# A change to a kernel

A Trainium2 kernel in raw Bass. Each change is traced through the code before it is run; then its result is given, and at the end why.

## The inputs

From the reference program:

~~~python
kernel_name = 'mk_seq_preln_d2_jaxref_r8_ab8d63'
~~~

The reference program's inputs, by name, type and shape:

~~~text
L0_attn_x: float32 [1, 1024, 256]
L0_attn_Wq: float32 [256, 256]
L0_attn_Wk: float32 [256, 256]
L0_attn_Wv: float32 [256, 256]
L0_attn_Wo: float32 [256, 256]
L0_ffn_w_gate_up: float32 [2048, 256]
L0_ffn_w_down: float32 [256, 1024]
L1_attn_wq: float32 [256, 2048]
L1_attn_wk: float32 [256, 512]
L1_attn_wv: float32 [256, 512]
L1_attn_wo: float32 [2048, 256]
L1_ffn_w_fc: float32 [1024, 256]
L1_ffn_w_proj: float32 [256, 1024]
~~~

## The kernel

This version passes the check below. Parts that the changes do not touch are left out, as marked.

~~~python
from contextlib import ExitStack
import concourse.bass as bass
from concourse import mybir
F32 = mybir.dt.float32
F32R = mybir.dt.float32r
F16 = mybir.dt.float16
BF16 = mybir.dt.bfloat16
ALU = mybir.AluOpType
ACT = mybir.ActivationFunctionType
AX = mybir.AxisListType
P = 128
BANK = 512
LN_EPS = 1e-5
BIT_EPS = 1e-6
Q_B = 128.0
MASKED = -1e30
def transformer_program(nc, x_in, wq_a, wk_a, wv_a, wo_a, w_gate_up, w_down,
                        wq_b, wk_b, wv_b, wo_b, w_fc, w_proj, cos_in, sin_in, out):
    T, C = x_in.shape[1], x_in.shape[2]
    NT = T // P
    KC = C // P
    F = w_down.shape[1]
    NF = F // P
    HEAD = 64
    NG = wk_b.shape[1] // HEAD
    NH = wq_b.shape[1] // HEAD
    assert NH == 4 * NG and T == 1024 and C == 256 and F == 1024
    base = (nc.sbuf_base + 31) // 32 * 32
    def sb(name, kb, shape, dt):
        return nc.alloc_sbuf_tensor_at(name, [P] + shape, dt, offset=base + int(kb * 1024))
    x = sb("x", 0, [NT, C], F32)
    xnT_hi = sb("xnT_hi", 8, [KC, T], F32R)
# ... lines 33 to 64 left out
    above = sb("above", 202, [2 * F], F16)
    tern = sb("tern", 56, [2, 2 * F], F16)
    fcT = sb("fcT", 96.5, [NF, KC, P], F16)
    pjT = sb("pjT", 100.5, [KC, NF, P], F16)
    rope_nat = sb("rope_nat", 34, [T], F32)
    cs = sb("cs", 38, [NT, P], F32)
    wv_nat = sb("wv_nat", 42, [KC, NG * HEAD], F32)
    wv_diag = sb("wv_diag", 54, [P], F32)
    wv_hi = sb("wv_hi", 46, [KC, NG * HEAD], F32R)
    wv_lo = sb("wv_lo", 50, [KC, NG * HEAD], F32R)
    v_hi = sb("v_hi", 80, [NT, NG, HEAD + 1], F16)
    v_lo = sb("v_lo", 88.25, [NT, NG * HEAD], F16)
    KQ = 5 * HEAD
    wkq_hi = sb("wkq_hi", 64.5, [KC, KQ], F32R)
    wkq_lo = sb("wkq_lo", 67, [KC, KQ], F32R)
    wo_nat = sb("wo_nat", 69.5, [2, C], F32)
    wo_hi = sb("wo_hi", 71.5, [2, C], F32R)
    wo_lo = sb("wo_lo", 73.5, [2, C], F32R)
    wkq_nat = sb("wkq_nat", 75.5, [KC, KQ], F32)
    t_cos = [sb(f"t_cos{b}", 35 + 1.25 * b, [5, HEAD], F32) for b in range(2)]
    t_sin = [sb(f"t_sin{b}", 124 + 1.25 * b, [5, HEAD], F32) for b in range(2)]
    roped = sb("roped", 112, [NT, 3 * P], F32)
    k_hi = [sb(f"k_hi{b}", 138 + 8 * b, [T], F32R) for b in range(2)]
    k_lo = [sb(f"k_lo{b}", 142 + 8 * b, [T], F32R) for b in range(2)]
    q_hi = [sb(f"q_hi{p}", 154 + 8 * p, [T], F32R) for p in range(2)]
    q_lo = [sb(f"q_lo{p}", 158 + 8 * p, [T], F32R) for p in range(2)]
    probs = [sb(f"probs{b}", 42 + 9 * b, [18 * P], F32) for b in range(2)]
    p16_hi = [sb(f"p16_hi{b}", 186 + 9 * b, [18 * P], F16) for b in range(2)]
    p16_lo = [sb(f"p16_lo{b}", 190.5 + 9 * b, [18 * P], F16) for b in range(2)]
    pT_hi = [sb(f"pT_hi{b}", kb, [18, P], F16) for b, kb in enumerate((26, 30.5, 104.5))]
    pT_lo = [sb(f"pT_lo{b}", kb, [18, P], F16) for b, kb in enumerate((60, 128, 132.5))]
    o32 = [sb(f"o32{b}", kb, [4, HEAD], F32) for b, kb in enumerate((109.5, 110.5, 78, 79))]
    oT_hi = sb("oT_hi", 170, [2, T], F32R)
    oT_lo = sb("oT_lo", 178, [2, T], F32R)
    scratch = [sb(f"scratch{b}", 139 + 0.5 * b, [P], F32) for b in range(5)]
    y = sb("y", 26, [NT, C], F32)
# ... lines 101 to 107 left out
    bit = sb("bit", 164, [11, NT], F32)
    def col(i, n=1):
        return small[:, i:i + n]
    neg_half = col(0)
    abs_sum = col(1, 2)
    gam = col(3, 2)
    thr = col(5, 2)
    nthr = col(7, 2)
    ngam = col(9, 2)
    wv_max = col(11)
    v_inv = col(13)
    v_scale = col(14)
    wv_all = col(15)
    nmax = small[:, 28:36]
    s_nmax = col(20, 2)
    s_scaled = col(22, 2)
    s_sum = col(24, 2)
    s_rec = col(26, 2)
    lrec = small[:, 44:52].rearrange("p (s u) -> p s u", s=2)
    def mean_of(st, i):
        return moments[:, st, 2 * i:2 * i + 1]
    with ExitStack() as ctx:
        PS = ctx.enter_context(nc.psum_tensor("PS", [P, 8 * BANK], F32))
        def bank(b, n=1):
            return PS[:, b * BANK:(b + n) * BANK]
        def two_chunks(b):
            return bank(b, 2).rearrange("p (m n) -> p m n", m=2)[:, :, 0:C]
        def sem(name):
            return ctx.enter_context(nc.semaphore(name))
# ... lines 137 to 169 left out
        above_done, tern_done = sem("above_done"), sem("tern_done")
        ternT_landed = sem("ternT_landed")
        wv_max_done, wv_all_done, v_scale_done = sem("wv_max_done"), sem("wv_all_done"), sem("v_scale_done")
        wv_diag_done, wv_spread_done = sem("wv_diag_done"), sem("wv_spread_done")
        wv_hi_done, wv_lo_done = sem("wv_hi_done"), sem("wv_lo_done")
        v_done, v_hi_done, v_lo_done = sem("v_done"), sem("v_hi_done"), sem("v_lo_done")
        csT_done, cs_kept = sem("csT_done"), sem("cs_kept")
        wkq_hi_done, wkq_split = sem("wkq_hi_done"), sem("wkq_split")
        wo_hi_done, wo_split = sem("wo_hi_done"), sem("wo_split")
        roped_raw, rope_mul, rope_added = sem("roped_raw"), sem("rope_mul"), sem("rope_added")
        qkT_done, qk_hi_done, qk_lo_done = sem("qkT_done"), sem("qk_hi_done"), sem("qk_lo_done")
        scores_done, nmax_done, exp_done = sem("scores_done"), sem("nmax_done"), sem("exp_done")
        p_hi_done, p_lo_done = sem("p_hi_done"), sem("p_lo_done")
# ... lines 183 to 196 left out
        def rows(w):
            return w.rearrange("(c p) n -> p c n", p=P)
        STEPS = 8 * NG
        PV_LAG = 3
        def of_step(G):
            g, n = G // 8, G % 8
            return g, n, n // 4, n % 4
        def blocks(G, part):
            r = G % 4
            return 4 - r if part else 5 + r
        def q_tile(G, part):
            return blocks(G, part) - 1
        def part_cols(G, part):
            n = 2 * blocks(G, 0)
            return slice(n, 18) if part else slice(0, n)
        JOBS = {0: ("q1t0", "q1t1", "r0"), 1: ("r1", "r2", "ot2"), 2: ("r3", "r4", ""), 3: ("ot3", "r5", "r6"),
                4: ("kt0", "wo0", "r7"), 5: ("", "wo1", "kt1"), 6: ("q0t0", "wo2", "q0t1"), 7: ("ot0", "wo3", "ot1")}
        def owner(G, name):
            g = G // 8
            if name[:2] == "wo" or name in ("ot2", "ot3"):
                return g - 1
            return g if name[:2] in ("ot", "q1") else g + 1
        def job(G, slot):
            if not 0 <= G < STEPS:
                return ""
            name = JOBS[G % 8][slot]
            return name if name and 0 <= owner(G, name) < NG else ""
        RING = []
        for G in range(STEPS):
            RING += [(G, job(G, 0))] if job(G, 0) else []
            RING += [(G, "pv")] if G >= PV_LAG else []
            RING += [(G, job(G, slot)) for slot in (1, 2) if job(G, slot)]
        RING += [(STEPS, "pv"), (STEPS + 1, "pv"), (STEPS + 1, "ot2"), (STEPS + 2, "pv"), (STEPS + 2, "ot3")]
        def side_bank(G, name):
            return 6 + RING.index((G, name)) % 2
        def qk_index(G, name):
            gg = owner(G, name)
            return {"q1t": 4 + 6 * gg, "kt": 6 * gg, "q0t": 2 + 6 * gg}[name[:-1]] + int(name[-1])
        HALVES = [slice(0, BANK), slice(BANK, 2 * BANK)]
        V_BANK = [0, 1, 6, 7, 0, 1, 2, 3]
        SCORE_BANK = ((0, 2), (4, 5))
        Q_SCALE = HEAD ** -0.5
        def both_heads(part):
            first, second = SCORE_BANK[part]
            return bank(first, 2 * (second - first)).rearrange("p (a n) -> p a n", a=2)
        def o_cols(oT, m):
            o = oT[:, m // 2, :]
            if m % 2:
                return o.rearrange("p (a n) -> p a n", a=4)[:, 0::3, :]
            return o[:, 2 * P:6 * P].rearrange("p (a n) -> p a n", a=2)
        block = ctx.enter_context(nc.Block())
        @block.sync
        def _(sp):
# ... lines 250 to 264 left out
            def load_wkq(g):
                sp.dma_start(wkq_nat[:, :, 0:HEAD], rows(wk_b)[:, :, g * HEAD:(g + 1) * HEAD]).then_inc(wkq_landed, 16)
                sp.dma_start(wkq_nat[:, :, HEAD:KQ],
                             rows(wq_b)[:, :, 4 * g * HEAD:4 * (g + 1) * HEAD]).then_inc(wkq_landed, 16)
            def load_wo(g):
                sp.dma_start(wo_nat[:], wo_b[2 * g * P:2 * (g + 1) * P, :].rearrange("(c p) n -> p c n", p=P))\
                  .then_inc(wo_landed, 16)
# ... lines 272 to 274 left out
            sp.dma_start(fcT[:].rearrange("p b q n -> p (b q) n"), tern[:, 0, :], transpose=True)\
              .then_inc(ternT_landed, 16)
            sp.dma_start(pjT[:].rearrange("p c i n -> p (c i) n"), tern[:, 1, :], transpose=True)\
              .then_inc(ternT_landed, 16)
            sp.wait_ge(wkq_split, 1)
            load_wkq(1)
            sp.wait_ge(ternT_landed, 32)
            def transpose_hi(G):
                sp.wait_ge(p_hi_done, 2 * G + 2)
                sp.dma_start(pT_hi[G % 3][:], p16_hi[G % 2][:], transpose=True).then_inc(pT_hi_landed[G % 3], 16)
            def transpose_lo(G):
                sp.wait_ge(p_lo_done, 2 * G + 2)
                sp.dma_start(pT_lo[G % 3][:], p16_lo[G % 2][:], transpose=True).then_inc(pT_lo_landed[G % 3], 16)
# ... lines 288 to 317 left out
            def rstd_pair(st, j, eps):
                v = moments[:, st, 4 * j + 1:4 * j + 4:2]
                pool.wait_ge(moments_done, st * NT + 2 * j + 2)
                nc.gpsimd.tensor_scalar(v, v, eps, None, ALU.add).then_inc(var_eps_done, 1)
                pool.wait_ge(var_eps_done, 4 * st + j + 1)
                nc.gpsimd.tensor_tensor(v, v, neg_half.broadcast_to([P, 2]), ALU.pow).then_inc(rstd_done, 1)
# ... lines 324 to 347 left out
            def rstd(st, i, eps):
                v = moments[:, st, 2 * i + 1:2 * i + 2]
                pool.wait_ge(moments_done, st * NT + i + 1)
                nc.gpsimd.tensor_scalar(v, v, eps, None, ALU.add).then_inc(var_eps_done, 1)
                pool.wait_ge(var_eps_done, (st - 1) * NT + i + 1)
                nc.gpsimd.tensor_tensor(v, v, neg_half, ALU.pow).then_inc(rstd_done, 1)
            def h_low(n):
                pool.wait_ge(h_hi_done, n + 1)
                nc.gpsimd.tensor_tensor(hT_lo[:, n, :], h32[:, n % 3, :], hT_hi[:, n, :].bitcast(F32),
                                        ALU.subtract).then_inc(h_lo_done, 1)
# ... lines 358 to 361 left out
            def split_wkq_low(g):
                pool.wait_ge(wkq_hi_done, g + 1)
                nc.gpsimd.tensor_tensor(wkq_lo[:], wkq_nat[:], wkq_hi[:].bitcast(F32),
                                        ALU.subtract).then_inc(wkq_split, 1)
            def split_wo_low(g):
                pool.wait_ge(wo_hi_done, g + 1)
                nc.gpsimd.tensor_tensor(wo_lo[:], wo_nat[:], wo_hi[:].bitcast(F32), ALU.subtract).then_inc(wo_split, 1)
            def rope_add(r):
                t, b = r % NT, r % 2
                pool.wait_ge(rope_mul, r + 1)
                both = [P, 2, HEAD]
                nc.gpsimd.tensor_tensor(roped[:, t, 0:P].rearrange("p (h d) -> p h d", h=2),
                                        t_cos[b][:, 0:1, :].broadcast_to(both),
                                        t_sin[b][:, 0:1, :].broadcast_to(both), ALU.add)
                nc.gpsimd.tensor_tensor(roped[:, t, P:3 * P], t_cos[b][:, 1:5, :].rearrange("p h d -> p (h d)"),
                                        t_sin[b][:, 1:5, :].rearrange("p h d -> p (h d)"),
                                        ALU.add).then_inc(rope_added, 1)
            def p_low(G, part):
                sl = part_cols(G, part)
                cols = slice(sl.start * P, sl.stop * P)
                pool.wait_ge(p_hi_done, 2 * G + part + 1)
                if G >= 2 and part == 0:
                    pool.wait_ge(pT_lo_landed[(G - 2) % 3], 16 * ((G - 2) // 3 + 1))
                nc.gpsimd.tensor_tensor(p16_lo[G % 2][:, cols], probs[G % 2][:, cols], p16_hi[G % 2][:, cols],
                                        ALU.subtract).then_inc(p_lo_done, 1)
# ... lines 387 to 410 left out
            def z_mean(t):
                pool.wait_ge(gelu_done, t + 1)
                nc.gpsimd.tensor_scalar(bit[:, 9, t:t + 1], bit[:, 8, t:t + 1], -1.0 / F, None,
                                        ALU.mult).then_inc(z_mean_done, 1)
            def z_rstd(t):
                v = bit[:, 10, t:t + 1]
                pool.wait_ge(z_squares_done, t + 1)
                nc.gpsimd.tensor_scalar(v, v, 1.0 / F, BIT_EPS, ALU.mult, ALU.add).then_inc(z_var_done, 1)
                pool.wait_ge(z_var_done, t + 1)
                nc.gpsimd.tensor_tensor(v, v, neg_half, ALU.pow).then_inc(z_rstd_done, 1)
# ... lines 421 to 426 left out
        def _(act):
            def x_high(st, hf, c, b):
                act.wait_ge(xT_done, 4 * st + 2 * hf + c + 1)
                dst = (yT_hi if st == 3 else xnT_hi)[:, c, hf * BANK:(hf + 1) * BANK]
                nc.scalar.copy(dst, bank(b)).then_inc(xT_hi_done, 1)
            def w_high(k):
                act.wait_ge(wT_done, k + 1)
                dst = wguT_hi[:, k % 2, (k // 2) * BANK:(k // 2 + 1) * BANK] if k < 8 else wdnT_hi[:, 2 * (k - 8):2 * (k - 7), :]
                src = bank(4 + k % 4) if k < 8 else bank(4 + k % 4).rearrange("p (i n) -> p i n", i=2)
                nc.scalar.copy(dst, src).then_inc(wT_hi_done, 1)
# ... lines 437 to 445 left out
            for m in range(KC):
                act.wait_ge(soft_dve, 2)
                nc.scalar.activation(attn_a[:, m, :], bank(m)[:, 0:C], ACT.Exp,
                                     bias=s_scaled[:, m:m + 1], scale=8 ** -0.5,
                                     accum_out=s_sum[:, m:m + 1]).then_inc(soft_act, 1)
            x_high(0, 1, 1, 7)
            for k in range(3):
# ... lines 453 to 459 left out
            for k in range(5, 8):
                w_high(k)
            nc.scalar.activation(col(61), s_sum[:, 0:1], ACT.Silu)
            for c in range(KC):
                x_high(1, 0, c, 4 + c)
# ... lines 465 to 488 left out
            def split_wkq_high(g):
                act.wait_ge(wkq_landed, 32 * (g + 1))
                if g:
                    act.wait_ge(roped_raw, NT * g)
                nc.scalar.copy(wkq_hi[:], wkq_nat[:]).then_inc(wkq_hi_done, 1)
            def split_wo_high(g):
                act.wait_ge(wo_landed, 16 * (g + 1))
                if g:
                    act.wait_ge(x_added, 8 + 4 * g)
                nc.scalar.copy(wo_hi[:], wo_nat[:]).then_inc(wo_hi_done, 1)
            def v_high(t):
                act.wait_ge(v_done, t + 1)
                act.wait_ge(v_scale_done, 3)
                nc.scalar.activation(v_hi[:, t, :, 0:HEAD], bank(V_BANK[t]).rearrange("p (g d) -> p g d", g=NG),
                                     ACT.Copy, scale=v_scale).then_inc(v_hi_done, 1)
            def qk_high(which, par, half, b, index):
                act.wait_ge(qkT_done, index + 1)
                if which == "k":
                    nc.scalar.copy(k_hi[par][:, HALVES[half]], bank(b)).then_inc(qk_hi_done, 1)
                else:
                    nc.scalar.mul(q_hi[par][:, HALVES[half]], bank(b), Q_SCALE).then_inc(qk_hi_done, 1)
            def oT_high(gg, m, b):
                act.wait_ge(oT_done, 4 * gg + m + 1)
                nc.scalar.copy(o_cols(oT_hi, m), bank(b).rearrange("p (a n) -> p a n", a=2)).then_inc(oT_hi_done, 1)
            def side(G, slot):
                name = job(G, slot)
                if name[:2] in ("q1", "q0"):
                    qk_high("q", int(name[1]), int(name[-1]), side_bank(G, name), qk_index(G, name))
                elif name[:2] == "kt":
                    qk_high("k", owner(G, name) % 2, int(name[-1]), side_bank(G, name), qk_index(G, name))
                elif name[:2] == "ot":
                    oT_high(owner(G, name), int(name[-1]), side_bank(G, name))
            def exp_unit(G, u):
                part, a = u // 2, u % 2
                w = blocks(G, part) * P
                start = part_cols(G, part).start * P + a * w
                act.wait_ge(nmax_done, 2 * G + part + 1)
                if G >= 2 and u == 0:
                    act.wait_ge(p_lo_done, 2 * (G - 2) + 2)
                src = SCORE_BANK[part][a] * BANK
                nc.scalar.activation(probs[G % 2][:, start:start + w], PS[:, src:src + w], ACT.Exp,
                                     bias=nmax[:, 4 * (G % 2) + u:4 * (G % 2) + u + 1]).then_inc(exp_done, 1)
            def p_high(G, part):
                sl = part_cols(G, part)
                cols = slice(sl.start * P, sl.stop * P)
                act.wait_ge(exp_done, 4 * G + 2 * part + 2)
                if G >= 2 and part == 0:
                    act.wait_ge(pT_hi_landed[(G - 2) % 3], 16 * ((G - 2) // 3 + 1))
                nc.scalar.copy(p16_hi[G % 2][:, cols], probs[G % 2][:, cols]).then_inc(p_hi_done, 1)
            split_wkq_high(0)
            for c in range(KC):
                x_high(2, 0, c, c)
            v_high(0)
            v_high(1)
            for c in range(KC):
                x_high(2, 1, c, 2 + c)
            for t in range(2, NT):
                v_high(t)
            qk_high("k", 0, 0, 4, 0)
            qk_high("q", 0, 0, 6, 1)
            qk_high("k", 0, 1, 5, 2)
            qk_high("q", 0, 1, 7, 3)
            split_wkq_high(1)
            for G in range(STEPS):
                g, n, p, r = of_step(G)
                side(G, 0)
                if G:
                    p_high(G - 1, 1)
                exp_unit(G, 0)
                exp_unit(G, 1)
                side(G, 1)
                exp_unit(G, 2)
                exp_unit(G, 3)
# ... lines 562 to 571 left out
            def z_high(t):
                act.wait_ge(zT_done, t + 1)
                nc.scalar.copy(zT_hi[:, t % 2], bank(4, 2).rearrange("p (i n) -> p i n", i=NF)).then_inc(zT_hi_done, 1)
            def gelu_of(t):
                act.wait_ge(fc_done, t + 1)
                if t >= 2:
                    act.wait_ge(z_squares_done, t - 1)
                nc.scalar.activation(gelu[:, t % 2, :], bank(2 * (t % 2), 2), ACT.Gelu, scale=bit[:, 3, t:t + 1],
                                     accum_out=bit[:, 8, t:t + 1]).then_inc(gelu_done, 1)
            def centre(t):
                act.wait_ge(z_mean_done, t + 1)
                if t >= 2:
                    act.wait_ge(zT_done, t - 1)
                nc.scalar.activation(z[:, t % 2, :], gelu[:, t % 2, :], ACT.Identity,
                                     bias=bit[:, 9, t:t + 1]).then_inc(z_centred, 1)
            def squares(t):
                if t:
                    act.wait_ge(z_squares_done, t)
                nc.scalar.activation(square[:], gelu[:, t % 2, :], ACT.Square, bias=bit[:, 9, t:t + 1],
                                     accum_out=bit[:, 10, t:t + 1]).then_inc(z_squares_done, 1)
# ... lines 592 to 607 left out
        def _(dve):
            def tile_moments(st, i):
                nc.vector.bn_stats(stats[:, 6 * i:6 * i + 6], x[:, i, :]).then_inc(stats_done, 1)
                dve.wait_ge(stats_done, st * NT + i + 1)
                nc.vector.bn_aggr(moments[:, st, 2 * i:2 * i + 2], stats[:, 6 * i:6 * i + 6]).then_inc(moments_done, 1)
            def normalise(st, i):
                dve.wait_ge(rstd_done, 4 * st + i // 2 + 1 if st < 2 else NT + i + 1)
                nc.vector.tensor_scalar(xn[:, i, :], x[:, i, :], mean_of(st, i), moments[:, st, 2 * i + 1:2 * i + 2],
                                        ALU.subtract, ALU.mult).then_inc(xn_done, 1)
            def x_low(st, hf, c, b):
                dve.wait_ge(xT_hi_done, 4 * st + 2 * hf + c + 1)
                sl = slice(hf * BANK, (hf + 1) * BANK)
                nc.vector.tensor_tensor(xnT_lo[:, c, sl], bank(b), xnT_hi[:, c, sl].bitcast(F32),
                                        ALU.subtract).then_inc(xT_lo_done, 1)
# ... lines 622 to 630 left out
            def w_low(k):
                dve.wait_ge(wT_hi_done, k + 1)
                if k < 8:
                    sl = slice((k // 2) * BANK, (k // 2 + 1) * BANK)
                    nc.vector.tensor_tensor(wguT_lo[:, k % 2, sl], bank(4 + k % 4), wguT_hi[:, k % 2, sl].bitcast(F32),
                                            ALU.subtract).then_inc(wT_lo_done, 1)
                else:
                    sl = slice(2 * (k - 8), 2 * (k - 7))
                    nc.vector.tensor_tensor(wdnT_lo[:, sl, :], bank(4 + k % 4).rearrange("p (i n) -> p i n", i=2),
                                            wdnT_hi[:, sl, :].bitcast(F32), ALU.subtract).then_inc(wT_lo_done, 1)
# ... lines 641 to 652 left out
            dve.wait_ge(soft_act, 2)
            nc.vector.reciprocal(s_rec, s_sum).then_inc(soft_dve, 1)
            dve.wait_ge(soft_dve, 3)
            for m in range(KC):
# ... lines 657 to 670 left out
            def add_pair(j, b, count):
                nc.vector.tensor_tensor(x[:, 2 * j:2 * j + 2, :], bank(b).rearrange("p (t n) -> p t n", t=2),
                                        x[:, 2 * j:2 * j + 2, :], ALU.add).then_inc(x_added, 1)
                dve.wait_ge(x_added, count)
            def mixed_add(j):
                dve.wait_ge(mixed_done, j + 1)
                add_pair(j, j, j + 1)
            def mixed_moments(j):
                tile_moments(1, 2 * j)
                tile_moments(1, 2 * j + 1)
            def mixed_pair(j):
                mixed_add(j)
                mixed_moments(j)
# ... lines 684 to 696 left out
            def h_tile(n):
                dve.wait_ge(silu_done, n + 1)
                if n >= 3:
                    dve.wait_ge(h_lo_done, n - 2)
                nc.vector.tensor_tensor(h32[:, n % 3, :], silu[:, n % 2, :], bank(2 * (n % 2) + 1),
                                        ALU.mult).then_inc(h_done, 1)
                dve.wait_ge(h_done, n + 1)
                nc.vector.tensor_copy(hT_hi[:, n, :], h32[:, n % 3, :]).then_inc(h_hi_done, 1)
            def add_down(j):
                dve.wait_ge(down_done, j + 1)
                add_pair(j, 4 + j, 4 + j + 1)
            def ternary(m):
                nat = ((wfc_nat, wpj_nat)[m])[:].rearrange("p a b -> p (a b)")
                if m:
                    dve.wait_ge(tern_done, 1)
                nc.vector.tensor_scalar(above[:], nat, thr[:, m:m + 1], None, ALU.is_gt).then_inc(above_done, 1)
                dve.wait_ge(above_done, m + 1)
                nc.vector.scalar_tensor_tensor(out=tern[:, m, :], in0=nat, scalar=nthr[:, m:m + 1], in1=above[:],
                                               op0=ALU.is_lt, op1=ALU.subtract).then_inc(tern_done, 1)
            for n in range(2 * NF):
# ... lines 717 to 747 left out
                if n == 10:
                    dve.wait_ge(wv_hi_done, 1)
                    nc.vector.tensor_tensor(wv_lo[:], wv_nat[:], wv_hi[:].bitcast(F32),
                                            ALU.subtract).then_inc(wv_lo_done, 1)
                if n == 11:
# ... lines 753 to 761 left out
                if n == 15:
                    normalise(2, 1)
                    normalise(2, 2)
                    normalise(2, 3)
            def v_low(t):
                dve.wait_ge(v_hi_done, t + 1)
                nc.vector.scalar_tensor_tensor(out=v_lo[:, t, :].rearrange("p (g d) -> p g d", g=NG),
                                               in0=bank(V_BANK[t]).rearrange("p (g d) -> p g d", g=NG),
                                               scalar=v_scale, in1=v_hi[:, t, :, 0:HEAD], op0=ALU.mult,
                                               op1=ALU.subtract).then_inc(v_lo_done, 1)
            def rope_products(r, b):
                t, d = r % NT, r % 2
                dve.wait_ge(roped_raw, r + 1)
                if r >= 2:
                    dve.wait_ge(rope_added, r - 1)
                heads = [P, 5, HEAD]
                raw = bank(b)[:, 0:KQ].rearrange("p (h d) -> p h d", h=5)
                nc.vector.tensor_tensor(t_cos[d][:], raw, cs[:, t, 0:HEAD].unsqueeze(1).broadcast_to(heads), ALU.mult)
                halves = [P, 5, 2, HEAD // 2]
                turned = bank(b)[:, 0:KQ].rearrange("p (h two d) -> p h two d", h=5, two=2)[:, :, ::-1, :]
                sines = cs[:, t, HEAD:P].rearrange("p (two d) -> p two d", two=2).unsqueeze(1).broadcast_to(halves)
                nc.vector.tensor_tensor(t_sin[d][:].rearrange("p h (two d) -> p h two d", two=2), turned, sines,
                                        ALU.mult).then_inc(rope_mul, 1)
            def qk_low(which, par, half, b, index):
                dve.wait_ge(qk_hi_done, index + 1)
                if which == "k":
                    nc.vector.tensor_tensor(k_lo[par][:, HALVES[half]], bank(b), k_hi[par][:, HALVES[half]].bitcast(F32),
                                            ALU.subtract).then_inc(qk_lo_done, 1)
                else:
                    nc.vector.scalar_tensor_tensor(out=q_lo[par][:, HALVES[half]], in0=bank(b), scalar=Q_SCALE,
                                                   in1=q_hi[par][:, HALVES[half]].bitcast(F32), op0=ALU.mult,
                                                   op1=ALU.subtract).then_inc(qk_lo_done, 1)
            add_down(2)
            tile_moments(2, 4)
# ... lines 796 to 802 left out
            normalise(2, 5)
            normalise(2, 6)
            normalise(2, 7)
            dve.wait_ge(cs_kept, 1)
            rope_products(0, 4)
            rope_products(1, 5)
            v_low(0)
            v_low(1)
            rope_products(2, 4)
            rope_products(3, 5)
            for c in range(KC):
                x_low(2, 1, c, 2 + c)
            v_low(2)
            v_low(3)
            rope_products(4, 4)
            rope_products(5, 5)
            v_low(4)
            v_low(5)
            rope_products(6, 4)
            rope_products(7, 5)
            v_low(6)
            v_low(7)
            qk_low("k", 0, 0, 4, 0)
            qk_low("q", 0, 0, 6, 1)
            qk_low("k", 0, 1, 5, 2)
            qk_low("q", 0, 1, 7, 3)
            def row_max(G, part):
                first = 4 * (G % 2) + 2 * part
                dve.wait_ge(scores_done, 2 * G + part + 1)
                nc.vector.tensor_reduce(nmax[:, first:first + 2], both_heads(part)[:, :, 0:blocks(G, part) * P],
                                        AX.X, ALU.max, negate=True).then_inc(nmax_done, 1)
            def normalise_o(G, b):
                o = bank(b)[:, 0:4 * (HEAD + 1)].rearrange("p (u d) -> p u d", u=4)
                dve.wait_ge(pv_done, G + 1)
                nc.vector.reciprocal(lrec[:, G % 2, :], o[:, :, HEAD]).then_inc(recip_done, 1)
                dve.wait_ge(recip_done, G + 1)
                nc.vector.tensor_tensor(o32[G % 4][:], o[:, :, 0:HEAD],
                                        lrec[:, G % 2, :].unsqueeze(2).broadcast_to([P, 4, HEAD]),
                                        ALU.mult).then_inc(norm_done, 1)
            def oT_low(gg, m, b):
                dve.wait_ge(oT_hi_done, 4 * gg + m + 1)
                nc.vector.tensor_tensor(o_cols(oT_lo, m), bank(b).rearrange("p (a n) -> p a n", a=2),
                                        o_cols(oT_hi, m).bitcast(F32), ALU.subtract).then_inc(oT_lo_done, 1)
            def add_out(count, j, b):
                dve.wait_ge(wo_done, count)
                nc.vector.scalar_tensor_tensor(out=x[:, 2 * j:2 * j + 2, :],
                                               in0=bank(b).rearrange("p (t n) -> p t n", t=2), scalar=v_inv,
                                               in1=x[:, 2 * j:2 * j + 2, :], op0=ALU.mult,
                                               op1=ALU.add).then_inc(x_added, 1)
            def side(G, slot):
                name = job(G, slot)
                if name[:2] in ("q1", "q0"):
                    qk_low("q", int(name[1]), int(name[-1]), side_bank(G, name), qk_index(G, name))
                elif name[:2] == "kt":
                    qk_low("k", owner(G, name) % 2, int(name[-1]), side_bank(G, name), qk_index(G, name))
                elif name[:2] == "ot":
                    oT_low(owner(G, name), int(name[-1]), side_bank(G, name))
                elif name[:2] == "wo":
                    j = int(name[-1])
                    add_out(4 * owner(G, name) + j + 1, j, side_bank(G, name))
                elif name[:1] == "r":
                    rope_products(NT * owner(G, name) + int(name[-1]), side_bank(G, name))
            for G in range(STEPS):
                side(G - 1, 2)
                row_max(G, 0)
                side(G, 0)
                if G >= PV_LAG:
                    normalise_o(G - PV_LAG, side_bank(G, "pv"))
                row_max(G, 1)
                side(G, 1)
            side(STEPS - 1, 2)
            for G in range(STEPS, STEPS + PV_LAG):
                normalise_o(G - PV_LAG, side_bank(G, "pv"))
                if G == STEPS + 1:
                    oT_low(NG - 1, 2, side_bank(G, "ot2"))
                if G == STEPS + 2:
                    oT_low(NG - 1, 3, side_bank(G, "ot3"))
            ADDS = 8 + 4 * (NG - 1)
            steps = [0]
            def step(ins):
                steps[0] += 1
                ins.then_inc(bit_step, 1)
                dve.wait_ge(bit_step, steps[0])
# ... lines 886 to 905 left out
            def y_low(hf):
                for c in range(KC):
                    dve.wait_ge(xT_hi_done, 12 + 2 * hf + c + 1)
                    sl = slice(hf * BANK, (hf + 1) * BANK)
                    nc.vector.scalar_tensor_tensor(out=yT_lo[:, c, sl], in0=bank(4 + 2 * hf + c), scalar=-Q_B,
                                                   in1=yT_hi[:, c, sl], op0=ALU.max,
                                                   op1=ALU.subtract).then_inc(xT_lo_done, 1)
# ... lines 913 to 923 left out
            def z_low(t):
                dve.wait_ge(zT_hi_done, t + 1)
                nc.vector.scalar_tensor_tensor(out=zT_lo[:, t % 2], in0=bank(4, 2).rearrange("p (i n) -> p i n", i=NF),
                                               scalar=-Q_B, in1=zT_hi[:, t % 2], op0=ALU.max,
                                               op1=ALU.subtract).then_inc(zT_lo_done, 1)
            def result(t):
                dve.wait_ge(z_rstd_done, t + 1)
                step(nc.vector.tensor_scalar(bit[:, 7, t:t + 1], bit[:, 5, t:t + 1], bit[:, 10, t:t + 1],
                                             ngam[:, 1:2], ALU.mult, ALU.mult))
                dve.wait_ge(pj_done, t + 1)
                nc.vector.scalar_tensor_tensor(out=x[:, t, :], in0=bank(6 + t % 2)[:, 0:C], scalar=bit[:, 7, t:t + 1],
                                               in1=x[:, t, :], op0=ALU.mult, op1=ALU.add).then_inc(result_done, 1)
# ... lines 936 to 951 left out
        def _(pe):
            def product(dst, pairs):
                for n, (lhsT, rhs) in enumerate(pairs):
                    last = nc.tensor.matmul(dst, lhsT, rhs, start=n == 0, stop=n == len(pairs) - 1)
                return last
            def three(lhs, rhs):
                return [(lhs[0], rhs[0]), (lhs[1], rhs[0]), (lhs[0], rhs[1])]
            def x_transposes(st, hf, first_bank):
                src = y if st == 3 else xn
                for c in range(KC):
                    for q in range(4):
                        i = 4 * hf + q
                        if c == 0 and st == 1:
                            pe.wait_ge(xn_done, NT + i + 1)
                        elif c == 0 and st > 1:
                            pe.wait_ge(y_done if st == 3 else xn_done, (0 if st == 3 else st * NT) + i + 1)
                        last = nc.tensor.transpose(bank(first_bank + 2 * hf + c)[:, q * P:(q + 1) * P],
                                                   src[:, i, c * P:(c + 1) * P], identf[:])
                    last.then_inc(xT_done, 1)
# ... lines 971 to 997 left out
            def chain(dst_bank, lhs, rhs):
                for m in range(KC):
                    product(bank(dst_bank + m)[:, 0:C],
                            [(lhs[:, c, m * P:(m + 1) * P], rhs[:, c, :]) for c in range(KC)]).then_inc(chain_pe, 1)
# ... lines 1002 to 1077 left out
            for n in range(2 * NF):
                gate_up(n)
                if n == 1:
                    x_transposes(1, 1, 4)
                if 3 <= n < 7:
                    w_transposes(5 + n)
# ... lines 1084 to 1102 left out
            down(2)
            x_transposes(2, 0, 0)
            down(3)
            def rope_project(r, b):
                if r % NT == 0:
                    pe.wait_ge(wkq_split, r // NT + 1)
                tok = slice((r % NT) * P, (r % NT + 1) * P)
                product(bank(b)[:, 0:KQ], [pr for c in range(KC) for pr in
                                           three((xnT_hi[:, c, tok], xnT_lo[:, c, tok]),
                                                 (wkq_hi[:, c, :], wkq_lo[:, c, :]))]).then_inc(roped_raw, 1)
            def values(t):
                tok = slice(t * P, (t + 1) * P)
                product(bank(V_BANK[t]), [pr for c in range(KC) for pr in
                                          three((xnT_hi[:, c, tok], xnT_lo[:, c, tok]),
                                                (wv_hi[:, c, :], wv_lo[:, c, :]))]).then_inc(v_done, 1)
            def qk_transposes(which, gg, half, b):
                first = {"k": 0, "q0": P, "q1": 2 * P}[which]
                pe.wait_ge(rope_added, NT * gg + 4 * (half + 1))
                for q in range(4):
                    last = nc.tensor.transpose(bank(b)[:, q * P:(q + 1) * P], roped[:, 4 * half + q, first:first + P],
                                               identf[:])
                last.then_inc(qkT_done, 1)
            pe.wait_ge(xT_lo_done, 10)
            rope_project(0, 4)
            rope_project(1, 5)
            pe.wait_ge(wv_lo_done, 1)
            values(0)
            values(1)
            pe.wait_ge(rope_mul, 1)
            rope_project(2, 4)
            pe.wait_ge(rope_mul, 2)
            rope_project(3, 5)
            x_transposes(2, 1, 0)
            values(2)
            values(3)
            pe.wait_ge(xT_lo_done, 12)
            pe.wait_ge(rope_mul, 3)
            rope_project(4, 4)
            pe.wait_ge(rope_mul, 4)
            rope_project(5, 5)
            pe.wait_ge(v_lo_done, 2)
            values(4)
            values(5)
            pe.wait_ge(rope_mul, 5)
            rope_project(6, 4)
            pe.wait_ge(rope_mul, 6)
            rope_project(7, 5)
            values(6)
            values(7)
            pe.wait_ge(rope_mul, 7)
            qk_transposes("k", 0, 0, 4)
            pe.wait_ge(v_lo_done, 3)
            qk_transposes("q0", 0, 0, 6)
            pe.wait_ge(rope_mul, 8)
            qk_transposes("k", 0, 1, 5)
            pe.wait_ge(v_lo_done, 4)
            qk_transposes("q0", 0, 1, 7)
            pe.wait_ge(v_lo_done, NT)
            pe.wait_ge(masks_ready, 1)
            def scores(G, part):
                g, n, p, r = of_step(G)
                if n == 0 and part == 0:
                    pe.wait_ge(qk_lo_done, 6 * g + 4)
                if n == 4 and part == 0:
                    pe.wait_ge(qk_lo_done, 6 * g + 6)
                if G:
                    pe.wait_ge(exp_done, 4 * (G - 1) + 2 * part + 2)
                i, width = q_tile(G, part), blocks(G, part) * P
                rows_of = (slice(0, HEAD), slice(HEAD, P))
                q_cols = slice(i * P, (i + 1) * P)
                for c0 in range(0, width, BANK):
                    w = min(width - c0, BANK)
                    cols = slice(c0, c0 + max(w, 256))
                    dst = [bank(SCORE_BANK[part][a] + c0 // BANK)[:, 0:max(w, 256)] for a in range(2)]
                    pairs = ((q_hi[p], k_hi[g % 2]), (q_lo[p], k_hi[g % 2]), (q_hi[p], k_lo[g % 2]))
                    for m, (q, k) in enumerate(pairs):
                        if m == 2 and c0 + w == width:
                            for picked, masked in zip(pick_rows, mask_rows):
                                for a in range(2):
                                    nc.tensor.matmul(dst[a][:, w - P:w], picked[rows_of[a], :], masked[rows_of[a], :],
                                                     start=False, stop=False, skip_group_check=True)
                        for a in range(2):
                            last = nc.tensor.matmul(dst[a], q[rows_of[a], q_cols], k[rows_of[a], cols],
                                                    start=m == 0, stop=m == 2)
                last.then_inc(scores_done, 1)
            def pv(G, b):
                g, buf, turn = G // 8, G % 3, G // 3 + 1
                o = bank(b)
                first = True
                for pT, landed in ((pT_hi, pT_hi_landed), (pT_lo, pT_lo_landed)):
                    pe.wait_ge(landed[buf], 16 * turn)
                    for part in range(2):
                        n, c = blocks(G, part), part_cols(G, part).start
                        for a in range(2):
                            u = (2 * part + a) * (HEAD + 1)
                            for j in range(n):
                                p_block = pT[buf][:, c + a * n + j, :]
                                last = nc.tensor.matmul(o[:, u:u + HEAD + 1], p_block, v_hi[:, j, g, :], start=first,
                                                        stop=False, skip_group_check=True)
                                first = False
                                if pT is pT_hi:
                                    nc.tensor.matmul(o[:, u:u + HEAD], p_block, v_lo[:, j, g * HEAD:(g + 1) * HEAD],
                                                     start=False, stop=False, skip_group_check=True)
                last.then_inc(pv_done, 1)
            def o_transposes(gg, m, b):
                pe.wait_ge(norm_done, 8 * gg + 2 * m + 2)
                tiles = sorted((q_tile(G, part), G, part) for G in (8 * gg + 2 * m, 8 * gg + 2 * m + 1)
                               for part in range(2))
                for at, (i, G, part) in enumerate(tiles):
                    o = o32[G % 4][:, 2 * part:2 * part + 2, :].rearrange("p u d -> p (u d)")
                    last = nc.tensor.transpose(bank(b)[:, at * P:(at + 1) * P], o, identf[:])
                last.then_inc(oT_done, 1)
            def out_project(gg, j, b):
                pe.wait_ge(wo_split, gg + 1)
                pe.wait_ge(oT_lo_done, 4 * gg + (3 if gg == NG - 1 and j in (1, 2) else 4))
                for t in (2 * j, 2 * j + 1):
                    tok = slice(t * P, (t + 1) * P)
                    last = product(bank(b)[:, (t % 2) * C:(t % 2 + 1) * C],
                                   [pr for p in range(2) for pr in
                                    three((oT_hi[:, p, tok], oT_lo[:, p, tok]), (wo_hi[:, p, :], wo_lo[:, p, :]))])
                last.then_inc(wo_done, 1)
            def emptied(G, name):
                if name == "pv":
                    pe.wait_ge(norm_done, G - PV_LAG + 1)
                elif name[:2] == "wo":
                    pe.wait_ge(x_added, 8 + 4 * owner(G, name) + int(name[-1]) + 1)
                elif name[:2] == "ot":
                    pe.wait_ge(oT_lo_done, 4 * (owner(G, name) if G < STEPS else NG - 1) + int(name[-1]) + 1)
                elif name[:1] == "r":
                    pe.wait_ge(rope_mul, NT * owner(G, name) + int(name[-1]) + 1)
                else:
                    pe.wait_ge(qk_lo_done, qk_index(G, name) + 1)
            def side(G, name):
                if not name:
                    return
                index = RING.index((G, name))
                if index >= 2:
                    emptied(*RING[index - 2])
                b = side_bank(G, name)
                if name == "pv":
                    pv(G - PV_LAG, b)
                elif name[:2] == "wo":
                    out_project(owner(G, name), int(name[-1]), b)
                elif name[:2] == "ot":
                    o_transposes(owner(G, name) if G < STEPS else NG - 1, int(name[-1]), b)
                elif name[:1] == "r":
                    rope_project(NT * owner(G, name) + int(name[-1]), b)
                else:
                    qk_transposes(name[:-2], owner(G, name), int(name[-1]), b)
            for G in range(STEPS):
                scores(G, 0)
                scores(G, 1)
                side(G, job(G, 0))
                if G >= PV_LAG:
                    side(G, "pv")
                side(G, job(G, 1))
                side(G, job(G, 2))
            side(STEPS, "pv")
            side(STEPS + 1, "pv")
            side(STEPS + 1, "ot2")
            pe.wait_ge(exp_done, 4 * STEPS)
            out_project(NG - 1, 1, 1)
            out_project(NG - 1, 2, 2)
            side(STEPS + 2, "pv")
            side(STEPS + 2, "ot3")
            out_project(NG - 1, 0, 0)
            out_project(NG - 1, 3, 3)
            x_transposes(3, 0, 4)
            def fc(t):
                if t == 0:
                    pe.wait_ge(ternT_landed, 32)
                if t >= 2:
                    pe.wait_ge(gelu_done, t - 1)
                elif t == 1:
                    pe.wait_ge(x_added, 8 + 4 * NG)
                pe.wait_ge(xT_lo_done, 14 if t < 4 else 16)
                tok = slice(t * P, (t + 1) * P)
                for n in range(2):
# ... lines 1281 to 1284 left out
            def z_transposes(t):
                pe.wait_ge(z_done, t + 1)
                if t >= 1:
                    pe.wait_ge(zT_lo_done, t)
                for i in range(NF):
                    last = nc.tensor.transpose(bank(4, 2)[:, i * P:(i + 1) * P], z[:, t % 2, i * P:(i + 1) * P],
                                               identf[:])
                last.then_inc(zT_done, 1)
            def pj(t):
                pe.wait_ge(zT_lo_done, t + 1)
                if t == 0:
                    pe.wait_ge(xT_lo_done, 16)
                if t >= 2:
                    pe.wait_ge(result_done, t - 1)
                product(bank(6 + t % 2)[:, 0:C], [(zT[:, t % 2, i, :], pjT[:, :, i, :])
                                                  for i in range(NF) for zT in (zT_hi, zT_lo)]).then_inc(pj_done, 1)
            fc(0)
            fc(1)
            x_transposes(3, 1, 4)
            for t in range(NT):
                if t + 2 < NT:
# ... lines 1306 to 1310 left out
_INS = ["L0_attn_x", "L0_attn_Wq", "L0_attn_Wk", "L0_attn_Wv", "L0_attn_Wo", "L0_ffn_w_gate_up", "L0_ffn_w_down",
        "L1_attn_wq", "L1_attn_wk", "L1_attn_wv", "L1_attn_wo", "L1_ffn_w_fc", "L1_ffn_w_proj"]
def rope_tables(tokens, head, heads):
    import numpy as np
    freqs = (np.float32(10000.0) ** (-np.arange(0, head, 2, dtype=np.float32) / np.float32(head))).astype(np.float32)
    theta = np.outer(freqs, np.arange(tokens, dtype=np.float32)).astype(np.float32)
    cos = np.cos(theta).astype(np.float32)
    sin = np.sin(theta).astype(np.float32)
    return (np.ascontiguousarray(np.concatenate([cos, cos] * heads)),
            np.ascontiguousarray(np.concatenate([-sin, sin] * heads)))
def kernel(**inputs):
# ... lines 1322 to 1329 left out
    args = [nc.dram_tensor(n, a.shape, _mybir.dt.from_np(a.dtype), kind="ExternalInput").ap() for n, a in arrays.items()]
    out = nc.dram_tensor("out_0", (1, 1024, 256), F32, kind="ExternalOutput").ap()
# ... lines 1332 to 1335 left out
~~~

## The check

Each version is built for the chip and then run in the instruction-level simulator with its race detector on. The run must end, and the outputs must be finite and agree with the reference within bounds. A version can fail by a data race, a semaphore race, a deadlock, NaN or inf, wrong values, a read of memory that it has not written, or a refusal by the build. The simulator fills memory that was never written with NaN and refuses most reads of bytes that still belong to an earlier tile.

## Change 1, to the kernel above

~~~diff
--- before.py
+++ after.py
@@ -71,7 +71,7 @@
     wv_nat = sb("wv_nat", 42, [KC, NG * HEAD], F32)
     wv_diag = sb("wv_diag", 54, [P], F32)
     wv_hi = sb("wv_hi", 46, [KC, NG * HEAD], F32R)
-    wv_lo = sb("wv_lo", 50, [KC, NG * HEAD], F32R)
+    wv_lo = sb("wv_lo", 42, [KC, NG * HEAD], F32R)
     v_hi = sb("v_hi", 80, [NT, NG, HEAD + 1], F16)
     v_lo = sb("v_lo", 88.25, [NT, NG * HEAD], F16)
     KQ = 5 * HEAD
@@ -88,7 +88,7 @@
     k_lo = [sb(f"k_lo{b}", 142 + 8 * b, [T], F32R) for b in range(2)]
     q_hi = [sb(f"q_hi{p}", 154 + 8 * p, [T], F32R) for p in range(2)]
     q_lo = [sb(f"q_lo{p}", 158 + 8 * p, [T], F32R) for p in range(2)]
-    probs = [sb(f"probs{b}", 42 + 9 * b, [18 * P], F32) for b in range(2)]
+    probs = [sb(f"probs{b}", 51 - 9 * b, [18 * P], F32) for b in range(2)]
     p16_hi = [sb(f"p16_hi{b}", 186 + 9 * b, [18 * P], F16) for b in range(2)]
     p16_lo = [sb(f"p16_lo{b}", 190.5 + 9 * b, [18 * P], F16) for b in range(2)]
     pT_hi = [sb(f"pT_hi{b}", kb, [18, P], F16) for b, kb in enumerate((26, 30.5, 104.5))]
@@ -209,17 +209,19 @@
         def part_cols(G, part):
             n = 2 * blocks(G, 0)
             return slice(n, 18) if part else slice(0, n)
+        RAMP_JOBS = {0: ("", "v6", "v7"), 1: ("r0", "q1t0", "q1t1"), 2: ("r1", "r2", ""), 3: ("r3", "r4", ""),
+                     4: ("kt0", "r5", "r6"), 5: ("", "r7", ""), 6: ("kt1", "q0t0", "q0t1"), 7: ("ot0", "", "ot1")}
         JOBS = {0: ("q1t0", "q1t1", "r0"), 1: ("r1", "r2", "ot2"), 2: ("r3", "r4", ""), 3: ("ot3", "r5", "r6"),
                 4: ("kt0", "wo0", "r7"), 5: ("", "wo1", "kt1"), 6: ("q0t0", "wo2", "q0t1"), 7: ("ot0", "wo3", "ot1")}
         def owner(G, name):
             g = G // 8
             if name[:2] == "wo" or name in ("ot2", "ot3"):
                 return g - 1
-            return g if name[:2] in ("ot", "q1") else g + 1
+            return g if name[:2] in ("ot", "q1") or name[:1] == "v" else g + 1
         def job(G, slot):
             if not 0 <= G < STEPS:
                 return ""
-            name = JOBS[G % 8][slot]
+            name = (JOBS if G >= 8 else RAMP_JOBS)[G % 8][slot]
             return name if name and 0 <= owner(G, name) < NG else ""
         RING = []
         for G in range(STEPS):
@@ -233,7 +235,7 @@
             gg = owner(G, name)
             return {"q1t": 4 + 6 * gg, "kt": 6 * gg, "q0t": 2 + 6 * gg}[name[:-1]] + int(name[-1])
         HALVES = [slice(0, BANK), slice(BANK, 2 * BANK)]
-        V_BANK = [0, 1, 6, 7, 0, 1, 2, 3]
+        V_BANK = [0, 1, 6, 3, 0, 7, 6, 7]
         SCORE_BANK = ((0, 2), (4, 5))
         Q_SCALE = HEAD ** -0.5
         def both_heads(part):
@@ -518,6 +520,8 @@
                     qk_high("k", owner(G, name) % 2, int(name[-1]), side_bank(G, name), qk_index(G, name))
                 elif name[:2] == "ot":
                     oT_high(owner(G, name), int(name[-1]), side_bank(G, name))
+                elif name[:1] == "v":
+                    v_high(int(name[-1]))
             def exp_unit(G, u):
                 part, a = u // 2, u % 2
                 w = blocks(G, part) * P
@@ -542,13 +546,17 @@
             v_high(1)
             for c in range(KC):
                 x_high(2, 1, c, 2 + c)
-            for t in range(2, NT):
-                v_high(t)
-            qk_high("k", 0, 0, 4, 0)
-            qk_high("q", 0, 0, 6, 1)
-            qk_high("k", 0, 1, 5, 2)
-            qk_high("q", 0, 1, 7, 3)
+            v_high(2)
+            qk_high("k", 0, 0, 7, 0)
+            qk_high("q", 0, 0, 2, 1)
+            v_high(3)
+            v_high(4)
+            nc.scalar.activation(col(60), s_sum[:, 0:1], ACT.Exp)
+            qk_high("k", 0, 1, 4, 2)
+            qk_high("q", 0, 1, 5, 3)
+            v_high(5)
             split_wkq_high(1)
+            act.wait_ge(ternT_landed, 32)
             for G in range(STEPS):
                 g, n, p, r = of_step(G)
                 side(G, 0)
@@ -809,23 +817,21 @@
             v_low(0)
             v_low(1)
             rope_products(2, 4)
-            rope_products(3, 5)
             for c in range(KC):
                 x_low(2, 1, c, 2 + c)
+            rope_products(3, 5)
             v_low(2)
-            v_low(3)
             rope_products(4, 4)
             rope_products(5, 5)
-            v_low(4)
-            v_low(5)
+            qk_low("k", 0, 0, 7, 0)
+            qk_low("q", 0, 0, 2, 1)
             rope_products(6, 4)
             rope_products(7, 5)
-            v_low(6)
-            v_low(7)
-            qk_low("k", 0, 0, 4, 0)
-            qk_low("q", 0, 0, 6, 1)
-            qk_low("k", 0, 1, 5, 2)
-            qk_low("q", 0, 1, 7, 3)
+            v_low(3)
+            v_low(4)
+            qk_low("k", 0, 1, 4, 2)
+            qk_low("q", 0, 1, 5, 3)
+            v_low(5)
             def row_max(G, part):
                 first = 4 * (G % 2) + 2 * part
                 dve.wait_ge(scores_done, 2 * G + part + 1)
@@ -862,6 +868,8 @@
                     add_out(4 * owner(G, name) + j + 1, j, side_bank(G, name))
                 elif name[:1] == "r":
                     rope_products(NT * owner(G, name) + int(name[-1]), side_bank(G, name))
+                elif name[:1] == "v":
+                    v_low(int(name[-1]))
             for G in range(STEPS):
                 side(G - 1, 2)
                 row_max(G, 0)
@@ -1128,36 +1136,33 @@
             pe.wait_ge(wv_lo_done, 1)
             values(0)
             values(1)
+            x_transposes(2, 1, 0)
             pe.wait_ge(rope_mul, 1)
             rope_project(2, 4)
             pe.wait_ge(rope_mul, 2)
             rope_project(3, 5)
-            x_transposes(2, 1, 0)
             values(2)
-            values(3)
             pe.wait_ge(xT_lo_done, 12)
             pe.wait_ge(rope_mul, 3)
             rope_project(4, 4)
             pe.wait_ge(rope_mul, 4)
             rope_project(5, 5)
-            pe.wait_ge(v_lo_done, 2)
-            values(4)
-            values(5)
+            qk_transposes("k", 0, 0, 7)
+            qk_transposes("q0", 0, 0, 2)
             pe.wait_ge(rope_mul, 5)
             rope_project(6, 4)
             pe.wait_ge(rope_mul, 6)
             rope_project(7, 5)
-            values(6)
-            values(7)
+            values(3)
+            pe.wait_ge(v_lo_done, 1)
+            values(4)
             pe.wait_ge(rope_mul, 7)
-            qk_transposes("k", 0, 0, 4)
-            pe.wait_ge(v_lo_done, 3)
-            qk_transposes("q0", 0, 0, 6)
+            qk_transposes("k", 0, 1, 4)
             pe.wait_ge(rope_mul, 8)
-            qk_transposes("k", 0, 1, 5)
-            pe.wait_ge(v_lo_done, 4)
-            qk_transposes("q0", 0, 1, 7)
-            pe.wait_ge(v_lo_done, NT)
+            qk_transposes("q0", 0, 1, 5)
+            pe.wait_ge(qk_lo_done, 1)
+            values(5)
+            pe.wait_ge(v_lo_done, 5)
             pe.wait_ge(masks_ready, 1)
             def scores(G, part):
                 g, n, p, r = of_step(G)
@@ -1222,7 +1227,9 @@
                                     three((oT_hi[:, p, tok], oT_lo[:, p, tok]), (wo_hi[:, p, :], wo_lo[:, p, :]))])
                 last.then_inc(wo_done, 1)
             def emptied(G, name):
-                if name == "pv":
+                if name[:1] == "v":
+                    pe.wait_ge(v_lo_done, int(name[-1]) + 1)
+                elif name == "pv":
                     pe.wait_ge(norm_done, G - PV_LAG + 1)
                 elif name[:2] == "wo":
                     pe.wait_ge(x_added, 8 + 4 * owner(G, name) + int(name[-1]) + 1)
@@ -1238,8 +1245,12 @@
                 index = RING.index((G, name))
                 if index >= 2:
                     emptied(*RING[index - 2])
+                elif name == "v7":
+                    pe.wait_ge(v_lo_done, 6)
                 b = side_bank(G, name)
-                if name == "pv":
+                if name[:1] == "v":
+                    values(int(name[-1]))
+                elif name == "pv":
                     pv(G - PV_LAG, b)
                 elif name[:2] == "wo":
                     out_project(owner(G, name), int(name[-1]), b)
~~~

### Trace

1. The diff, hunk by hunk.
- `wv_lo` moves from 50 to 42 KiB, the place of `wv_nat`.
- `probs[0]` moves to 51 KiB and `probs[1]` to 42 KiB.
- `RAMP_JOBS` serves G<8, with new jobs "v6" and "v7"; `owner` and `job` follow.
- `V_BANK` becomes [0,1,6,3,0,7,6,7].
- ACT: a "v" side job, reordered prologue drains, a dummy Exp into `col(60)`, and a wait for `ternT_landed` 32.
- DVE: reordered prologue drains and a "v" side job.
- PE: `x_transposes(2,1,0)` earlier, new banks and waits in the prologue.
- PE `emptied` and `side`: "v" cases, plus `v_lo_done` 6 for "v7".

2. `wv_lo` over `wv_nat`. `v_hi` ends at or below 88.25 KiB and `v_lo` starts there, which fits NG=8, so both tensors are [2,512] of 4 bytes: 42 to 46 KiB. The subtract reads and writes the same element of the same row, one pass in ascending order on both sides. ACT's read of `wv_nat` is closed by `dve.wait_ge(wv_hi_done, 1)`.

3. `probs`: 18*128*4 = 9216 bytes each. `probs[0]` covers 51 to 60 KiB and meets `tern` (56 to 64), which the two sp transposes read. The first writer is `exp_unit(0,0)`, and `act.wait_ge(ternT_landed, 32)` precedes it with the full count of two DMAs. `probs[1]` covers 42 to 51 KiB and meets `wv_lo` (42 to 46) and `wv_hi` (46 to 50), still read by `values(6)` and `values(7)` in G=0. Can `exp_unit(1,0)` overtake them? It waits `nmax_done` 3, hence `scores_done` 3, and `scores(1,0)` follows both on PE, where matmuls complete in program order. That holds.

4. PE prologue banks.
- `x_transposes(2,1,0)` fills banks 2 and 3. Their last users are the gate/up tiles. The `gate_up` and `down` bodies are partly left out, so their waits are not guessed at. The wait for `xn_done` 24 also puts `add_down(3)` first.
- `values(2)`: bank 6, emptied by `add_down(2)`, earlier on DVE.
- `rope_project(4,4)` and `(5,5)` wait `rope_mul` 3 and 4. k half 0 goes to bank 7, emptied by `add_down(3)`. q0 half 0 goes to bank 2, free after `xT_lo_done` 12.
- `values(3)`: bank 3, the same wait. `values(4)`: bank 0, after `v_lo_done` 1.
- k half 1: bank 4, after `rope_mul` 7. q0 half 1: bank 5, after `rope_mul` 8. `values(5)`: bank 7, after `qk_lo_done` 1.
- G=0 scores use banks 0 to 5: `v_lo_done` 5 covers values 0 to 4, and `qk_lo_done` 4 covers the transposes.

5. Counter order. DVE drains v as 0,1,2,3,4,5 and qk as k0,q0,k1,q1; ACT drains v and qk in the same orders, and PE produces them so. Is there a cycle? PE before `rope_project(6,4)` needs `rope_mul` 5, which DVE gives before `qk_low("k",0,0,7,0)`. PE's wait right before `values(5)` needs only that first `qk_low`. DVE's `x_low(2,1)` needs ACT after `v_high(1)`, and PE has issued both products and transposes. No cycle appears.

6. Ring. RING starts (0,v6), (0,v7), (1,r0), (1,q1t0), (1,q1t1), (2,r1), (2,r2). Indices 0 and 1 give banks 6 and 7, equal to `V_BANK[6]` and `V_BANK[7]`. Bank 6 was emptied of v2 by `v_lo_done` 5; bank 7 of v5 by the new wait for 6. r0 waits `v_lo_done` 7 and q1t0 waits 8. DVE drains v6 in `side(0,1)` and v7 in `side(0,2)`, before `side(1,0)`. qk indices run 4,5 at G=1, 6 at G=4, 7,8,9 at G=6, then 10 at G=8. Rope indices run 8 to 15 in order, and kt1 at G=6 follows r7 at G=5. The counts agree.

7. Contents of `roped` across that new order. Group 0 rows are written by rope_add 0 to 7. `qk_transposes("q1",0,0,b)` reads `roped[:, 4 * half + q, first:first + P]` with half=0, first=256: tiles 0 to 3, columns 256 to 383. Its data wait is only `rope_added` 4. r0 belongs to group 1: r=8, t=8%8=0, and `rope_add(8)` writes `roped[:, t, P:3 * P]`, tile 0, columns 128 to 383. Those are bytes q1t0 reads.

8. What kept these apart? In `JOBS`, G=0 is `("q1t0", "q1t1", "r0")`: both q1 transposes precede `rope_project(8)` on PE, so `roped_raw` 9, `rope_mul` 9 and then the Pool write all follow the reads. `RAMP_JOBS` has `1: ("r0", "q1t0", "q1t1")`. PE now issues `rope_project(8, 6)` first, then q1t0 in bank 7 after `v_lo_done` 8. DVE takes `rope_products(8)` in `side(1,0)`, waiting `roped_raw` 9 and `rope_added` 7. Pool's `rope_add(8)` waits only `pool.wait_ge(rope_mul, r + 1)` = 9. Nothing in that chain includes `qkT_done` 5.

9. Does another chain order them? Pool's loop calling `rope_add` is left out. ACT runs `side(1,1)`, the q1t0 drain, before `exp_unit(1,2)`, so `p_high(1,1)` follows q1t0. If Pool called `rope_add(8)` after `p_low(1,1)`, the read would be ordered by accident. No printed line of `rope_add` gives that, and DVE has its products ready in the first half of G=1. q1t1 reads tiles 4 to 7; r4 to r7 come at G=3 and later, after it on PE. So the exposed pair is q1t0 against `rope_add(8)` on tile 0. If the write lands first, tile 0's group 0 queries become group 1's, a wrong value; the overlap itself is met earlier.

10. Remaining places. The dummy Exp reads `s_sum`, finished earlier on ACT and waited by DVE; the width of `small` is left out, though `col(61)` is already used. The output is a scratch column that no printed line reads, and a large finite sum could overflow there. At G=8 the list returns to `JOBS`, where q1t0 and q1t1 again precede r0.

11. Weighing. Bank reuse, counters and the two SBUF moves close on printed waits. The fault is the placing of r0 ahead of q1t0 in the ramp: a Pool write to `roped` tile 0 with no printed order after the PE read of the same bytes. Only the unseen place of Pool's call could hide it. The forecast is a data race, with wrong values as its consequence.

Verdict before the run: it fails with a data race (chance of passing: 14 in 100).

### Result

The version failed with a data race.

~~~text
RaceCondition: Single-core race (core 0)
WRITE(roped_107) without proper synchronization with prior op READ(roped_107) which is PE instruction #745, but this WRITE is only synchronized with PE instructions through #744.
Prior Instruction I-5027 :  PE Matmult wait:S[rope_added]>=4 out=[dt.float32@PS_set+3584:[[4096, 128], [1, 128]]] in=[dt.float32@identf_52_set:[[128, 128], [1, 128]], dt.float32@roped_107_set+256:[[3072, 128], [1, 128]]] start_tensor_calc=True stop_tensor_calc=True is_transpose=True tile_size=(128, 128) tile_position=(0, 0) 
Current Instruction I-718 :  PL TensorTensor out=[dt.float32@roped_107_set+128:[[3072, 128], [1, 256]]] in=[dt.float32@t_cos0_103_set+64:[[320, 128], [1, 256]], dt.float32@t_sin0_105_set+64:[[320, 128], [1, 256]]] op=AluOpType.add  update:S[rope_added]++1
~~~

## Trying a fix

Steps 7 to 9 found it: I-5027, PE #745, is a q1 transpose waiting `rope_added` 4; I-718 is the Pool write of columns 128 to 383, synchronized only through #744. Restoring q1t0, q1t1, r0 at G=1 supplies the order through `roped_raw` and `rope_mul`, without another semaphore.

~~~diff
--- before.py
+++ after.py
@@ -210,5 +210,5 @@
             n = 2 * blocks(G, 0)
             return slice(n, 18) if part else slice(0, n)
-        RAMP_JOBS = {0: ("", "v6", "v7"), 1: ("r0", "q1t0", "q1t1"), 2: ("r1", "r2", ""), 3: ("r3", "r4", ""),
+        RAMP_JOBS = {0: ("", "v6", "v7"), 1: ("q1t0", "q1t1", "r0"), 2: ("r1", "r2", ""), 3: ("r3", "r4", ""),
                      4: ("kt0", "r5", "r6"), 5: ("", "r7", ""), 6: ("kt1", "q0t0", "q0t1"), 7: ("ot0", "", "ot1")}
         JOBS = {0: ("q1t0", "q1t1", "r0"), 1: ("r1", "r2", "ot2"), 2: ("r3", "r4", ""), 3: ("ot3", "r5", "r6"),
~~~

Both q1 transposes now precede `rope_project(8)` on PE, so `roped_raw` 9, `rope_mul` 9 and the Pool write follow the reads. The ring keeps its length; q1t0, q1t1 and r0 take banks 6, 7 and 6, and every engine derives its job from the same table. The q and rope counts stay in order. The left-out Pool loop and a hidden fault in the reordered prologue are the remaining risks, smaller than the evidence for passing. Chance of passing: 82 in 100.

The patched version passed the check.

The run confirms that q1t0, q1t1, r0 at G=1 removes the race and that no second fault shows in the simulator; the patched version was not run on a chip. The patch cures the fault, and gives up only the head start of r0, which now waits for q1t0's `qk_lo_done`. The forecast's "every engine derives its job from the same table" is printed for ACT, DVE and PE; for Pool it was a guess, since its loop is left out.

## Why change 1 failed

The deciding rule is that an engine's write must wait for something that follows another engine's last read of the same bytes. It rests on the code and on the Trainium skill's account of engines that run unsynchronised. Before the change, `JOBS` put q1t0 and q1t1 ahead of r0, and matmuls complete in program order, so `roped_raw` 9 implied that the reads were over. A chip is exposed too: group 1's values could replace group 0's queries in tile 0.

The trace in hindsight. Steps 7 and 8 decided it, and both hold. Step 9 left open whether the unseen place of Pool's `rope_add(8)` call ordered the pair by accident; the message settles that it did not. Step 4 rested on the left-out parts of `gate_up` and `down`, so step 11 said too much with "close on printed waits". Step 10 rested on the left-out width of `small`; the patched version passes with those lines as they are, which clears them for the simulator. It also keeps the moves of steps 2 and 3.

To carry over. When a job table is reordered, check for each job that overwrites a shared buffer whether its only link to the old data's last read was one engine's issue order. If it was, keep that order or add a wait that covers the read. Here, with no such wait, the projection that starts the rewrite of a `roped` tile had to follow the transposes that read it.
